# First hand-synchronised version of the graph-attention plus residual layer-norm kernel: prologue, masked-softmax pipeline over five engines, and epilogue

A Trainium2 kernel in raw Bass, reviewed for correctness before it was run.

## The reference

~~~python
import numpy as np
import jax
import jax.numpy as jnp
def _softmax(x, axis=-1):
    return jax.nn.softmax(x, axis=axis)
def _gelu(x):
    return jax.nn.gelu(x, approximate=True)
def _silu(x):
    return jax.nn.silu(x)
def _sigmoid(x):
    return jax.nn.sigmoid(x)
def _layernorm(x, axis=-1, eps=1e-5):
    m = jnp.mean(x, axis=axis, keepdims=True)
    v = jnp.var(x, axis=axis, keepdims=True)
    return (x - m) / jnp.sqrt(v + eps)
def _scatter_add(tgt, idx, src, axis=0):
    return tgt.at[idx].add(src)
def _segment_sum(src, seg, n):
    return jax.ops.segment_sum(src, seg, n)
kernel_name = 'mk_adj_resnorm_d1_adj_64_a9d521'
def setup_inputs(seed: int = 0):
    np.random.seed(seed)
    _w = jnp.asarray
    def _rec_inputs():
        import jax
        import jax.numpy as jnp
        _gk = jax.random.key(seed)
        x = -9.806e-05 + 1 * jax.random.normal(jax.random.fold_in(_gk, 1), (8192, 64), jnp.float32)
        _a = jax.random.bernoulli(jax.random.fold_in(_gk, 2), 0.000976562, (8192, 8192))
        adj = _a.astype(jnp.int32)
        return x, adj
    x, adj = _rec_inputs()
    def _L0_gnn_setup():
        import jax, jax.numpy as jnp
        import numpy as np
        ALPHA = 0.2
        NEG_BIG = -9000000000000000.0
        key = jax.random.key(seed)
        k1, k2, k3, k4, k5 = jax.random.split(key, 5)
        N, M, F_in, F_out = (8192, 8192, 64, 64)
        item_embs = jax.random.normal(k1, (N, F_in), dtype=jnp.float32)
        entity_embs = jax.random.normal(k2, (M, F_in), dtype=jnp.float32)
        adj = jax.random.randint(k3, (N, M), 0, 2, dtype=jnp.int32)
        W = jax.random.normal(k4, (F_in, F_out), dtype=jnp.float32)
        a = jax.random.normal(k5, (2 * F_out, 1), dtype=jnp.float32)
        return {'item_embs': item_embs, 'entity_embs': entity_embs, 'adj': adj, 'W': W, 'a': a}
    _L0_gnn_all = _L0_gnn_setup()
    _L0_gnn_in = {k: v for k, v in _L0_gnn_all.items() if k in ('entity_embs', 'W', 'a', )}
    del _L0_gnn_all
    return {
        "x": x,
        "adj": adj,
        "L0_gnn_entity_embs": _L0_gnn_in["entity_embs"],
        "L0_gnn_W": _L0_gnn_in["W"],
        "L0_gnn_a": _L0_gnn_in["a"],
    }
def reference(x, adj, L0_gnn_entity_embs, L0_gnn_W, L0_gnn_a):
    import jax
    import jax.numpy as jnp
    def _L0_gnn_ref(item_embs, entity_embs, adj, W, a):
        import jax, jax.numpy as jnp
        import numpy as np
        ALPHA = 0.2
        NEG_BIG = -9000000000000000.0
        F_out = W.shape[1]
        Wh = item_embs @ W
        We = entity_embs @ W
        a1 = a[:F_out, 0]
        a2 = a[F_out:, 0]
        scores = (Wh @ a1)[:, None] + (We @ a2)[None, :]
        e = jnp.where(scores > 0, scores, ALPHA * scores)
        e = jnp.where(adj > 0, e, NEG_BIG)
        attention = jax.nn.softmax(e, axis=1)
        entity_emb_weighted = attention @ entity_embs
        h_prime = entity_emb_weighted + item_embs
        return jax.nn.elu(h_prime)
    x = _layernorm(x + _L0_gnn_ref(x, L0_gnn_entity_embs, adj, L0_gnn_W, L0_gnn_a), axis=-1)
    return x
_drawn_inputs = setup_inputs
def setup_inputs(seed=0):
    import zlib
    import numpy as np
    out = dict(_drawn_inputs(seed))
    spreads = {}
    factors = {}
    for name, (base, spread) in spreads.items():
        noise = np.random.default_rng([zlib.crc32(name.encode()), seed]).standard_normal(out[name].shape)
        drawn = base * np.exp(spread * noise) if base else spread * noise
        out[name] = jnp.asarray(drawn.astype(out[name].dtype))
    for name, factor in factors.items():
        out[name] = (out[name] * factor).astype(out[name].dtype)
    return out
~~~

## The kernel

A first version; none has passed the check yet.

The kernel computes single-head graph attention, adds the residual, applies ELU and layer-normalises, in 16 super-blocks of 512 rows. Scores are built transposed, with entities on partitions: TensorE puts the row guard and the transposed adjacency mark into one of four PSUM banks, VectorE adds the leaky-ReLU part, and ScalarE takes the exponential. TensorE then forms the weighted sum while GpSimd accumulates the denominators. Adjacency is cast to bf16 by DMA and double-buffered, and the row maxima and guards of the next block are computed during the current one, with explicit semaphores and two initial credits for the ring buffers.

~~~python
import concourse.bass as bass
from concourse import mybir
from contextlib import ExitStack
def gat_resnorm_kernel(
    nc: bass.Bass,
    x: bass.AP,
    adj: bass.AP,
    ent: bass.AP,
    w: bass.AP,
    a: bass.AP,
    v_row_dram: bass.AP,
    out: bass.AP,
):
    fp32 = mybir.dt.float32
    bf16 = mybir.dt.bfloat16
    ALU = mybir.AluOpType
    ACT = mybir.ActivationFunctionType
    AX = mybir.AxisListType
    P = 128
    N, F = x.shape
    M = ent.shape[0]
    SB = 512
    NB = SB // P
    NS = N // SB
    NT = M // P
    NPAIR = NT // 2
    HALF = M // 2
    NH = M // HALF
    QC = 1024
    QB = HALF // QC
    NQ = NH * NB * QB
    LEAD = 4
    ALPHA = 0.2
    BIG = 2.0 ** 53
    EPS = 1e-5
    CREDIT = 2
    x_rows = x.rearrange("(n p) f -> p n f", p=P)
    out_rows = out.rearrange("(n p) f -> p n f", p=P)
    adj_rows = adj.rearrange("(n p) m -> p n m", p=P)
    ent_tiles = ent.rearrange("(t p) f -> p t f", p=P)
    ctx = ExitStack()
    with ctx:
        def sb(name, shape, dt):
            return ctx.enter_context(nc.sbuf_tensor(name, shape, dt))
        def pb(name, shape, dt):
            return ctx.enter_context(nc.psum_tensor(name, shape, dt))
        def sem(name):
            return ctx.enter_context(nc.semaphore(name))
        marks = [sb(f"marks{i}", [P, NB, M], bf16) for i in range(2)]
        v_bcast = sb("v_bcast", [P, M], fp32)
        ent_sb = sb("ent_sb", [P, NT, F], fp32)
        expo = sb("expo", [P, 2, SB], fp32)
        probs = sb("probs", [P, 2, 2, SB], fp32)
        dsum = sb("dsum", [P, 2, SB], fp32)
        w8_bcast = sb("w8_bcast", [P, 2, SB], fp32)
        hsum = sb("hsum", [P, SB], fp32)
        w8_diag = hsum
        x_sb = sb("x_sb", [P, NB, F], fp32)
        y_a = sb("y_a", [P, NB, F], fp32)
        y_b = sb("y_b", [P, NB, F], fp32)
        d_rows = sb("d_rows", [P, 2, SB], bf16)
        ident_f = sb("ident_f", [P, P], fp32)
        ident_b = sb("ident_b", [P, P], bf16)
        neg_ident = sb("neg_ident", [P, P], bf16)
        ones_b = sb("ones_b", [P, P], bf16)
        ones_f = sb("ones_f", [P, P], fp32)
        fold = sb("fold", [P, F], fp32)
        v_col = sb("v_col", [P, NT], fp32)
        nv8_col = sb("nv8_col", [P, NT], fp32)
        w_col = sb("w_col", [P, N // P], fp32)
        mean_ent = sb("mean_ent", [P, 1, F], fp32)
        w_cur = sb("w_cur", [P, NB], fp32)
        w8_cur = sb("w8_cur", [P, NB], fp32)
        vmax_part = sb("vmax_part", [P, NB, NH * QB], fp32)
        g_a = sb("g_a", [P, NB], fp32)
        g_b = sb("g_b", [P, NB], fp32)
        g_c = sb("g_c", [P, NB], fp32)
        d_parts = sb("d_parts", [P, NB, 3], bf16)
        e_a = sb("e_a", [P, NB, 1], fp32)
        e_b = sb("e_b", [P, NB, 1], fp32)
        e_flag = sb("e_flag", [P, NB, 1], fp32)
        e_rstd = sb("e_rstd", [P, NB, 1], fp32)
        zero = sb("zero", [P, 1, 1], fp32)
        minus_half = sb("minus_half", [P, NB, 1], fp32)
        early = marks[1][:, :, :].rearrange("p b m -> p (b m)").bitcast(fp32)
        x_all = early[:, 0:N // P * F].rearrange("p (n f) -> p n f", f=F)
        prod = early[:, 4096:8192].rearrange("p (n f) -> p n f", f=F)
        w_in = early[0:F, 8192:8192 + F]
        wT = early[0:F, 8320:8320 + F]
        a_in = early[0:F, 8448:8450]
        a_wide = early[0:F, 8576:8576 + 2 * P].rearrange("p (c n) -> p c n", c=2)
        wa = early[:, 8960:8960 + 2 * F].rearrange("p (c o f) -> p c o f", c=2, o=1)
        v_rows = early[0:NT, 9216:9216 + P]
        mean_w = early[:, 9472:9472 + P]
        exp_ps = [pb(f"exp_ps{i}", [P, SB], fp32) for i in range(LEAD)]
        h_ps = pb("h_ps", [P, SB], fp32)
        epi_ps = pb("epi_ps", [P, NB, P], fp32)
        misc_ps = epi_ps[:, :, :].rearrange("p b f -> p (b f)")
        junk_ps = pb("junk_ps", [P, QC], fp32)
        adj_loaded = [[[sem(f"adj_loaded{i}{h}{b}") for b in range(NB)] for h in range(NH)] for i in range(2)]
        const_loaded = sem("const_loaded")
        x_all_loaded = sem("x_all_loaded")
        ent_loaded = sem("ent_loaded")
        v_stored = sem("v_stored")
        v_bcast_loaded = sem("v_bcast_loaded")
        pool_const = sem("pool_const")
        pro_dve = sem("pro_dve")
        pro_pe = sem("pro_pe")
        marked = sem("marked")
        maxed = sem("maxed")
        guard_step = sem("guard_step")
        d_rows_ps_ready = sem("d_rows_ps_ready")
        d_rows_ready = sem("d_rows_ready")
        w8_diag_ready = sem("w8_diag_ready")
        w8_ps_ready = sem("w8_ps_ready")
        w8_ready = sem("w8_ready")
        masked = sem("masked")
        expo_ready = sem("expo_ready")
        exp_done = sem("exp_done")
        summed = sem("summed")
        pv_done = sem("pv_done")
        h_copied = sem("h_copied")
        epi_ready = sem("epi_ready")
        epi_step = sem("epi_step")
        elu_exp = sem("elu_exp")
        rstd_ready = sem("rstd_ready")
        x_loaded = sem("x_loaded")
        out_stored = sem("out_stored")
        PRO_V, PRO_X, PRO_DVE = 8, 10, 13
        NGUARD = 11
        NEPI = 16
        def step_columns(q):
            h, r = divmod(q, NB * QB)
            b, k = divmod(r, QB)
            return h, b, h * QB + k
        MARK_AT = [int(1.7 * q) for q in range(NQ)]
        MAX_AT = [t + 2 for t in MARK_AT]
        GUARD_AT = NT - 7
        assert MAX_AT[-1] < GUARD_AT
        block = ctx.enter_context(nc.Block())
        @block.sync
        def _(sp):
            sp.dma_start(w_in, w).then_inc(const_loaded, 16)
            for c in range(2):
                sp.dma_start(a_in[:, c:c + 1], a[c * F:(c + 1) * F, :]).then_inc(const_loaded, 16)
            sp.dma_start(ent_sb[:, :, :], ent_tiles).then_inc(ent_loaded, 16)
            sp.dma_start(x_all, x_rows).then_inc(x_all_loaded, 16)
            sp.wait_ge(pro_dve, PRO_V)
            sp.dma_start(v_row_dram, v_rows).then_inc(v_stored, 16)
            sp.wait_ge(v_stored, 16)
            sp.dma_start(v_bcast[:, :], v_row_dram.rearrange("t p -> (t p)").partition_broadcast(P))\
              .then_inc(v_bcast_loaded, 16)
            sp.dma_start(x_sb[:, :, :], x_rows[:, 0:NB, :]).then_inc(x_loaded, 16)
            def store(s):
                sp.wait_ge(epi_step, (s + 1) * NEPI)
                sp.dma_start(out_rows[:, bass.ds(s * NB, NB), :], y_b[:, :, :]).then_inc(out_stored, 16)
            with sp.Fori(0, NS - 1) as s:
                store(s)
                sp.dma_start(x_sb[:, :, :], x_rows[:, bass.ds((s + 1) * NB, NB), :]).then_inc(x_loaded, 16)
            store(NS - 1)
            sp.wait_ge(out_stored, 16 * NS)
        @block.gpsimd
        def _(pool):
            def load(s, par, h):
                for b in range(NB):
                    pool.dma_start(marks[par][:, b, h * HALF:(h + 1) * HALF],
                                   adj_rows[:, bass.ds(s * NB + b, 1), h * HALF:(h + 1) * HALF]
                                   .rearrange("p o m -> p (o m)")).then_inc(adj_loaded[par][h][b], 16)
            load(0, 0, 0)
            load(0, 0, 1)
            pool.memset(ident_f[:, :], 0.0).then_inc(pool_const, 1)
            pool.wait_ge(pool_const, 1)
            pool.affine_select(out=ident_f[:, :], in_=ident_f[:, :], compare_op=ALU.not_equal, fill=1.0,
                               base=0, pattern=[[-1, P]], channel_multiplier=1).then_inc(pool_const, 1)
            pool.memset(ones_f[:, :], 1.0).then_inc(pool_const, 1)
            pool.memset(mean_w, 1.0 / M).then_inc(pool_const, 1)
            pool.memset(ones_b[:, :], 1.0).then_inc(pool_const, 1)
            pool.memset(minus_half[:, :, :], -0.5).then_inc(pool_const, 1)
            pool.memset(zero[:, :, :], 0.0).then_inc(pool_const, 1)
            pool.memset(d_rows[:, :, :], 0.0).then_inc(pool_const, 1)
            pool.wait_ge(pro_dve, PRO_DVE)
            pool.wait_ge(v_stored, 16)
            load(1, 1, 0)
            def period(s, par, last=False, load_next=True, load_after=True, first=False):
                for pair in range(NPAIR):
                    g = s * NPAIR + pair
                    pool.wait_ge(exp_done, (g + 1) * 2 + CREDIT)
                    if pair == 0:
                        if not first:
                            pool.wait_ge(epi_ready, s)
                        pool.tensor_tensor(dsum[:, :, :], probs[:, 0, :, :],
                                           zero[:, :, :].broadcast_to([P, 2, SB]), ALU.add).then_inc(summed, 1)
                    else:
                        pool.wait_ge(summed, g + CREDIT)
                        pool.tensor_tensor(dsum[:, :, :], dsum[:, :, :], probs[:, pair % 2, :, :],
                                           ALU.add).then_inc(summed, 1)
                    if pair == 1 and load_next:
                        if not first:
                            pool.wait_ge(masked, s * NT)
                        load(s + 1, 1 - par, 1)
                    if pair == 17 and load_after:
                        pool.wait_ge(masked, s * NT + NT // 2)
                        load(s + 2, par, 0)
                    if pair == 12 and not first:
                        pool.wait_ge(epi_step, (s - 1) * NEPI + NEPI - 1)
                        pool.tensor_tensor(e_rstd[:, :, :], e_a[:, :, :], minus_half[:, :, :],
                                           ALU.pow).then_inc(rstd_ready, 1)
            pool.sem_inc(summed, CREDIT)
            period(0, 0, first=True)
            with pool.Fori(0, (NS - 4) // 2) as k:
                period(k * 2 + 1, 1)
                period(k * 2 + 2, 0)
            period(NS - 3, 1)
            period(NS - 2, 0, load_after=False)
            period(NS - 1, 1, load_next=False, load_after=False)
            pool.wait_ge(epi_step, (NS - 1) * NEPI + NEPI - 1)
            pool.tensor_tensor(e_rstd[:, :, :], e_a[:, :, :], minus_half[:, :, :],
                               ALU.pow).then_inc(rstd_ready, 1)
        @block.scalar
        def _(act):
            def mark(s, par, q):
                h, b, c = step_columns(q)
                if q % QB == 0:
                    act.wait_ge(adj_loaded[par][h][b], load_count(s, par))
                piece = marks[par][:, b, c * QC:(c + 1) * QC]
                nc.scalar.activation(piece, piece, ACT.Relu, scale=-BIG, bias=BIG).then_inc(marked, 1)
            def load_count(s, par):
                return (s - par) * 8 + 16
            def copy_d_rows(s, par):
                act.wait_ge(d_rows_ps_ready, s + 1)
                nc.scalar.activation(d_rows[0:3, par, :], misc_ps[0:3, :], ACT.Copy).then_inc(d_rows_ready, 1)
            def diag_w8(s):
                act.wait_ge(guard_step, s * NGUARD + 6)
                for b in range(NB):
                    ins = nc.scalar.activation(w8_diag[:, b * P:(b + 1) * P], ident_f[:, :], ACT.Copy,
                                               scale=w8_cur[:, b:b + 1])
                ins.then_inc(w8_diag_ready, 1)
            def copy_w8(s, par):
                act.wait_ge(w8_ps_ready, s + 1)
                nc.scalar.activation(w8_bcast[:, par, :], misc_ps[:, :], ACT.Copy).then_inc(w8_ready, 1)
            def copy_h(s):
                act.wait_ge(pv_done, (s + 1) * NPAIR + CREDIT)
                nc.scalar.activation(hsum[:, :], h_ps[:, :], ACT.Copy).then_inc(h_copied, 1)
            def exp_of_h(s):
                act.wait_ge(epi_step, s * NEPI + 8)
                nc.scalar.activation(y_b[:, :, :], y_b[:, :, :], ACT.Exp).then_inc(elu_exp, 1)
            def period(s, par, last=False, first=False):
                for t in range(NT):
                    g = s * NT + t
                    act.wait_ge(expo_ready, g + 1)
                    if t % 2 == 0:
                        act.wait_ge(pv_done, s * NPAIR + t // 2 + 1)
                        act.wait_ge(summed, s * NPAIR + t // 2 + 1)
                    nc.scalar.activation(probs[:, t // 2 % 2, t % 2, :], expo[:, t % 2, :], ACT.Exp,
                                         bias=v_col[:, t:t + 1]).then_inc(exp_done, 1)
                    if t == 1 and not first:
                        copy_h(s - 1)
                    if t == 18 and not first:
                        exp_of_h(s - 1)
                    if not last:
                        if t in MARK_AT:
                            mark(s + 1, 1 - par, MARK_AT.index(t))
                        if t == GUARD_AT + 1:
                            copy_d_rows(s + 1, 1 - par)
                            diag_w8(s + 1)
                        if t == GUARD_AT + 3:
                            copy_w8(s + 1, 1 - par)
            act.sem_inc(exp_done, CREDIT)
            for q in range(NQ):
                mark(0, 0, q)
            act.wait_ge(pool_const, 8)
            copy_d_rows(0, 0)
            diag_w8(0)
            copy_w8(0, 0)
            period(0, 0, first=True)
            with act.Fori(0, (NS - 2) // 2) as k:
                period(k * 2 + 1, 1)
                period(k * 2 + 2, 0)
            period(NS - 1, 1, last=True)
            copy_h(NS - 1)
            exp_of_h(NS - 1)
        @block.vector
        def _(dve):
            def chained(ins, semaphore, count):
                ins.then_inc(semaphore, 1)
                dve.wait_ge(semaphore, count)
            dve.wait_ge(pool_const, 8)
            nc.vector.tensor_copy(ident_b[:, :], ident_f[:, :]).then_inc(pro_dve, 1)
            nc.vector.tensor_scalar(neg_ident[:, :], ident_f[:, :], -1.0, None, ALU.mult).then_inc(pro_dve, 1)
            dve.wait_ge(const_loaded, 48)
            for c in range(2):
                ins = nc.vector.tensor_scalar(a_wide[:, c, :], ones_f[0:F, :], a_in[:, c:c + 1], None, ALU.mult)
            ins.then_inc(pro_dve, 1)
            dve.wait_ge(pro_pe, 1)
            nc.vector.tensor_copy(wT, misc_ps[0:F, 0:F]).then_inc(pro_dve, 1)
            dve.wait_ge(pro_pe, 2)
            chained(nc.vector.tensor_copy(wa[:, :, 0, :],
                                          misc_ps[:, 128:128 + 2 * F].rearrange("p (c f) -> p c f", c=2)),
                    pro_dve, 5)
            dve.wait_ge(ent_loaded, 16)
            chained(nc.vector.tensor_tensor(prod, ent_sb[:, :, :], wa[:, 1, :, :].broadcast_to([P, NT, F]), ALU.mult),
                    pro_dve, 6)
            chained(nc.vector.tensor_reduce(v_col[:, :], prod, AX.X, ALU.add), pro_dve, 7)
            dve.wait_ge(pro_pe, 3)
            nc.vector.tensor_copy(v_rows, epi_ps[0:NT, 0, :]).then_inc(pro_dve, 1)
            dve.wait_ge(x_all_loaded, 16)
            chained(nc.vector.tensor_tensor(prod, x_all, wa[:, 0, :, :].broadcast_to([P, N // P, F]), ALU.mult),
                    pro_dve, PRO_V + 1)
            chained(nc.vector.tensor_reduce(w_col[:, :], prod, AX.X, ALU.add), pro_dve, PRO_X)
            nc.vector.tensor_scalar(nv8_col[:, :], v_col[:, :], -(1.0 - ALPHA), None, ALU.mult).then_inc(pro_dve, 1)
            nc.vector.tensor_tensor(fold[:, :], ident_f[:, 0:F], ident_f[:, F:2 * F], ALU.add).then_inc(pro_dve, 1)
            dve.wait_ge(pro_pe, 4)
            chained(nc.vector.tensor_copy(mean_ent[:, 0, :], epi_ps[:, 1, 0:F]), pro_dve, PRO_DVE)
            dve.wait_ge(v_bcast_loaded, 16)
            def row_max(s, par, q):
                _, b, c = step_columns(q)
                nc.vector.tensor_tensor_reduce(out=junk_ps[:, :], in0=v_bcast[:, c * QC:(c + 1) * QC],
                                               in1=marks[par][:, b, c * QC:(c + 1) * QC], scale=1.0,
                                               scalar=-3.0e38, op0=ALU.subtract, op1=ALU.max,
                                               accum_out=vmax_part[:, b, c:c + 1]).then_inc(maxed, 1)
            def guard(s):
                n = s * NGUARD
                dve.wait_ge(maxed, (s + 1) * NQ)
                nc.vector.tensor_reduce(g_a[:, :], vmax_part[:, :, :], AX.X, ALU.max).then_inc(guard_step, 1)
                chained(nc.vector.tensor_copy(w_cur[:, :], w_col[:, bass.ds(s * NB, NB)]), guard_step, n + 2)
                chained(nc.vector.tensor_tensor(g_b[:, :], g_a[:, :], w_cur[:, :], ALU.add), guard_step, n + 3)
                chained(nc.vector.scalar_tensor_tensor(out=g_a[:, :], in0=g_b[:, :], scalar=ALPHA, in1=g_b[:, :],
                                                       op0=ALU.mult, op1=ALU.max), guard_step, n + 4)
                chained(nc.vector.scalar_tensor_tensor(out=g_b[:, :], in0=w_cur[:, :], scalar=ALPHA, in1=g_a[:, :],
                                                       op0=ALU.mult, op1=ALU.subtract), guard_step, n + 5)
                chained(nc.vector.tensor_scalar(w8_cur[:, :], w_cur[:, :], 1.0 - ALPHA, None, ALU.mult),
                        guard_step, n + 6)
                chained(nc.vector.tensor_copy(d_parts[:, :, 0], g_b[:, :]), guard_step, n + 7)
                chained(nc.vector.tensor_tensor(g_a[:, :], g_b[:, :], d_parts[:, :, 0], ALU.subtract),
                        guard_step, n + 8)
                chained(nc.vector.tensor_copy(d_parts[:, :, 1], g_a[:, :]), guard_step, n + 9)
                chained(nc.vector.tensor_tensor(g_c[:, :], g_a[:, :], d_parts[:, :, 1], ALU.subtract),
                        guard_step, n + 10)
                chained(nc.vector.tensor_copy(d_parts[:, :, 2], g_c[:, :]), guard_step, n + 11)
            def wide(col):
                return col.broadcast_to([P, NB, F])
            def end_a(s):
                n = s * NEPI
                h, den = epi_ps[:, :, 0:F], epi_ps[:, :, F:F + 1]
                dve.wait_ge(epi_ready, s + 1)
                chained(nc.vector.tensor_scalar(e_flag[:, :, :], den, 0.0, None, ALU.is_equal), epi_step, n + 1)
                chained(nc.vector.tensor_tensor(e_a[:, :, :], den, e_flag[:, :, :], ALU.add), epi_step, n + 2)
                chained(nc.vector.reciprocal(e_b[:, :, :], e_a[:, :, :]), epi_step, n + 3)
                nc.vector.tensor_tensor(y_a[:, :, :], h, wide(e_b[:, :, :]), ALU.mult).then_inc(epi_step, 1)
                if not (isinstance(s, int) and s == 0):
                    dve.wait_ge(out_stored, s * 16)
                chained(nc.vector.tensor_tensor(y_b[:, :, :], mean_ent[:, :, :].broadcast_to([P, NB, F]),
                                                wide(e_flag[:, :, :]), ALU.mult), epi_step, n + 5)
                chained(nc.vector.tensor_tensor(y_a[:, :, :], y_a[:, :, :], y_b[:, :, :], ALU.add), epi_step, n + 6)
                dve.wait_ge(x_loaded, (s + 1) * 16)
                chained(nc.vector.tensor_tensor(y_a[:, :, :], y_a[:, :, :], x_sb[:, :, :], ALU.add), epi_step, n + 7)
                chained(nc.vector.tensor_scalar(y_b[:, :, :], y_a[:, :, :], 0.0, None, ALU.min), epi_step, n + 8)
            def end_b(s):
                n = s * NEPI
                dve.wait_ge(elu_exp, s + 1)
                chained(nc.vector.scalar_tensor_tensor(out=y_a[:, :, :], in0=y_a[:, :, :], scalar=0.0,
                                                       in1=y_b[:, :, :], op0=ALU.max, op1=ALU.add), epi_step, n + 9)
                chained(nc.vector.scalar_tensor_tensor(out=y_a[:, :, :], in0=y_a[:, :, :], scalar=-1.0,
                                                       in1=x_sb[:, :, :], op0=ALU.add, op1=ALU.add), epi_step, n + 10)
                chained(nc.vector.tensor_reduce(e_a[:, :, 0], y_a[:, :, :], AX.X, ALU.add), epi_step, n + 11)
                chained(nc.vector.scalar_tensor_tensor(out=y_a[:, :, :], in0=wide(e_a[:, :, :]), scalar=-1.0 / F,
                                                       in1=y_a[:, :, :], op0=ALU.mult, op1=ALU.add), epi_step, n + 12)
                chained(nc.vector.tensor_tensor(y_b[:, :, :], y_a[:, :, :], y_a[:, :, :], ALU.mult), epi_step, n + 13)
                chained(nc.vector.tensor_reduce(e_b[:, :, 0], y_b[:, :, :], AX.X, ALU.add), epi_step, n + 14)
                chained(nc.vector.tensor_scalar(e_a[:, :, :], e_b[:, :, :], 1.0 / F, EPS, ALU.mult, ALU.add),
                        epi_step, n + 15)
            def end_c(s):
                n = s * NEPI
                dve.wait_ge(rstd_ready, s + 1)
                nc.vector.tensor_tensor(y_b[:, :, :], y_a[:, :, :], wide(e_rstd[:, :, :]), ALU.mult)\
                    .then_inc(epi_step, 1)
            def period(s, par, last=False, first=False):
                for t in range(NT):
                    g = s * NT + t
                    if t == 0:
                        dve.wait_ge(w8_ready, s + 1)
                    if not last and t in MAX_AT:
                        dve.wait_ge(marked, (s + 1) * NQ + MAX_AT.index(t) + 1)
                    dve.wait_ge(masked, g + 1)
                    dve.wait_ge(exp_done, g + 1)
                    nc.vector.scalar_tensor_tensor(out=expo[:, t % 2, :], in0=w8_bcast[:, par, :],
                                                   scalar=nv8_col[:, t:t + 1], in1=exp_ps[t % LEAD][:, :],
                                                   op0=ALU.max, op1=ALU.add).then_inc(expo_ready, 1)
                    if not first:
                        if t == 12:
                            end_a(s - 1)
                        if t == 20:
                            end_b(s - 1)
                        if t == 28:
                            end_c(s - 1)
                    if not last:
                        if t in MAX_AT:
                            row_max(s + 1, 1 - par, MAX_AT.index(t))
                        if t == GUARD_AT:
                            guard(s + 1)
            for q in range(NQ):
                dve.wait_ge(marked, q + 1)
                row_max(0, 0, q)
            guard(0)
            period(0, 0, first=True)
            with dve.Fori(0, (NS - 2) // 2) as k:
                period(k * 2 + 1, 1)
                period(k * 2 + 2, 0)
            period(NS - 1, 1, last=True)
            end_a(NS - 1)
            end_b(NS - 1)
            end_c(NS - 1)
        @block.tensor
        def _(pe):
            pe.wait_ge(pool_const, 8)
            pe.wait_ge(const_loaded, 48)
            nc.tensor.matmul(misc_ps[0:F, 0:F], w_in, ident_f[0:F, 0:F], start=True, stop=True).then_inc(pro_pe, 1)
            pe.wait_ge(pro_dve, 4)
            for c in range(2):
                mm = nc.tensor.matmul(misc_ps[:, 128 + c * F:128 + (c + 1) * F], a_wide[:, c, :], wT,
                                      start=True, stop=True)
            mm.then_inc(pro_pe, 1)
            pe.wait_ge(pro_dve, 7)
            nc.tensor.matmul(epi_ps[0:NT, 0, :], v_col[:, :], ident_f[:, :], start=True, stop=True)\
                .then_inc(pro_pe, 1)
            for t in range(NT):
                mm = nc.tensor.matmul(epi_ps[:, 1, 0:F], mean_w, ent_sb[:, t, :], start=(t == 0), stop=(t == NT - 1))
            mm.then_inc(pro_pe, 1)
            def mask(s, par, t, wait=True):
                if wait:
                    pe.wait_ge(expo_ready, s * NT + t - LEAD + 1)
                if t == 0:
                    pe.wait_ge(d_rows_ready, s + 1)
                bank = exp_ps[t % LEAD]
                nc.tensor.matmul(bank[:, :], ones_b[:, :], d_rows[:, par, :], start=True, stop=False)
                for b in range(NB):
                    mm = nc.tensor.matmul(bank[:, b * P:(b + 1) * P], marks[par][:, b, t * P:(t + 1) * P],
                                          neg_ident[:, :], start=False, stop=(b == NB - 1),
                                          skip_group_check=True)
                mm.then_inc(masked, 1)
            def weighted(s, pair):
                pe.wait_ge(exp_done, (s * NPAIR + pair + 1) * 2 + CREDIT)
                for i in range(2):
                    mm = nc.tensor.matmul(h_ps[i * F:(i + 1) * F, :], ent_sb[:, 2 * pair + i, :],
                                          probs[:, pair % 2, i, :], start=(pair == 0), stop=(pair == NPAIR - 1),
                                          skip_group_check=True)
                mm.then_inc(pv_done, 1)
            def guard_rows(s):
                pe.wait_ge(guard_step, s * NGUARD + 11)
                if not (isinstance(s, int) and s == 0):
                    pe.wait_ge(w8_ready, s)
                for b in range(NB):
                    mm = nc.tensor.matmul(misc_ps[0:3, b * P:(b + 1) * P], d_parts[:, b, :], ident_b[:, :],
                                          start=True, stop=True)
                mm.then_inc(d_rows_ps_ready, 1)
            def guard_w8(s):
                pe.wait_ge(d_rows_ready, s + 1)
                pe.wait_ge(w8_diag_ready, s + 1)
                nc.tensor.matmul(misc_ps[:, :], ones_f[:, :], w8_diag[:, :], start=True, stop=True)\
                    .then_inc(w8_ps_ready, 1)
            def turn(s):
                pe.wait_ge(h_copied, s + 1)
                pe.wait_ge(summed, (s + 1) * NPAIR + CREDIT)
                if not (isinstance(s, int) and s == 0):
                    pe.wait_ge(epi_step, s * NEPI)
                for b in range(NB):
                    nc.tensor.matmul(epi_ps[:, b, 0:F], hsum[:, b * P:(b + 1) * P], fold[:, :],
                                     start=True, stop=True)
                    for i in range(2):
                        mm = nc.tensor.matmul(epi_ps[:, b, F:F + 1], dsum[:, i, b * P:(b + 1) * P],
                                              ones_f[:, 0:1], start=(i == 0), stop=(i == 1))
                mm.then_inc(epi_ready, 1)
            def period(s, par, last=False, first=False):
                for t in range(NT):
                    if t + LEAD < NT:
                        mask(s, par, t + LEAD)
                    elif not last:
                        mask(s + 1, 1 - par, t + LEAD - NT)
                    if t % 2 == 1:
                        if t == 1 and not first:
                            pe.wait_ge(h_copied, s)
                        weighted(s, t // 2)
                    if t == 2 and not first:
                        turn(s - 1)
                    if not last and t == GUARD_AT + 1:
                        guard_rows(s + 1)
                    if not last and t == GUARD_AT + 2:
                        guard_w8(s + 1)
            pe.sem_inc(pv_done, CREDIT)
            pe.wait_ge(pro_dve, PRO_DVE)
            guard_rows(0)
            guard_w8(0)
            for t in range(LEAD):
                mask(0, 0, t, wait=False)
            period(0, 0, first=True)
            with pe.Fori(0, (NS - 2) // 2) as k:
                period(k * 2 + 1, 1)
                period(k * 2 + 2, 0)
            period(NS - 1, 1, last=True)
            turn(NS - 1)
_INS = ["x", "adj", "L0_gnn_entity_embs", "L0_gnn_W", "L0_gnn_a"]
def kernel(**inputs):
    import numpy as _np
    import concourse.bacc as _bacc
    from concourse import mybir as _mybir
    from concourse.bass_utils import run_bass_kernel_spmd as _run
    nc = _bacc.Bacc("TRN2", target_bir_lowering=False, num_devices=1)
    arrays, args = {}, []
    for name in _INS:
        a = _np.ascontiguousarray(inputs[name])
        arrays[f"in_{name}_dram"] = a
        args.append(nc.dram_tensor(f"in_{name}_dram", a.shape, _mybir.dt.from_np(a.dtype), kind="ExternalInput").ap())
    entities = inputs["L0_gnn_entity_embs"].shape[0]
    scratch = nc.dram_tensor("v_row_dram", (entities // 128, 128), _mybir.dt.float32, kind="Internal").ap()
    shape = tuple(inputs["x"].shape)
    out = nc.dram_tensor("out_0_dram", shape, _mybir.dt.float32, kind="ExternalOutput").ap()
    gat_resnorm_kernel(nc, *args, scratch, out)
    r = _run(nc, [arrays], core_ids=[0])
    return r.results[0]["out_0_dram"]
~~~

## The check

The check is the build for the chip, then a run in the instruction-level simulator with its race detector on. The run must end, and the outputs must be finite and agree with the reference within bounds. The ways it can end:

A. it passes
B. a data race: two accesses to the same memory (SBUF, PSUM or DRAM) that nothing orders, a PSUM bank conflict among them
C. a semaphore race: a wait that different increments can meet, or an increment or clear that is not ordered with a wait and can change what the wait sees
D. deadlock or hang: instructions wait on each other for ever, whether the build finds the cycle, the simulator stops, or the run times out
E. NaN or inf turns up in an output or on the way
F. wrong values: finite, but they differ from the reference by more than the check allows
G. a read of memory that was never written or still holds another tile's data, or an access out of bounds
H. the build refuses the kernel: no space, an operand or instruction that the hardware rules do not allow, or a check of the builder such as low-precision accumulation
I. the chip stops the program with an error

## The review, before the run

**PSUM space.** `exp_ps` takes four banks, `h_ps` one, `epi_ps` one (`misc_ps` is a view of it) and `junk_ps` two. All eight are used, so the shared `epi_ps`/`misc_ps` bank carries the most risk.

**The shared bank in the prologue.**
- W transpose: the write raises `pro_pe` to 1, VectorE copies `wT`, and PE waits for `pro_dve` 4. Ordered.
- `wa`: the write raises `pro_pe` to 2, VectorE copies, and PE waits for `pro_dve` 7. Ordered.
- `v_rows`: PE writes `epi_ps[0:NT, 0, :]` and raises `pro_pe` to 3. VectorE then runs `nc.vector.tensor_copy(v_rows, epi_ps[0:NT, 0, :])`, which raises `pro_dve` to 8.
- PE does not wait for that 8. It goes straight into 64 matmuls `nc.tensor.matmul(epi_ps[:, 1, 0:F], mean_w, ent_sb[:, t, :], ...)`.

The read covers columns 0–127 of partitions 0–63. The writes cover columns 128–191 of partitions 0–127. The bytes are disjoint, but bank and quadrants 0 and 1 are the same.

The Trainium skill's PSUM page says a TensorE write and a VectorE access to one bank and quadrant collide even at disjoint columns, so they must be ordered by bank. PE's next `pro_dve` wait is `PRO_DVE`, after all 64 matmuls. The copy is released by `pro_pe` 3, just as the 64 fp32 matmuls begin, so the two also overlap in time. A wait for `PRO_V` before the mean loop is missing. This place deserves the least trust.

**The shared bank in steady state.**
- `guard_rows` waits for `w8_ready` and `guard_step`; the latter follows `end_a`'s reads in VectorE order.
- `guard_w8` waits for `d_rows_ready`.
- `turn` comes after `copy_w8` through `w8_ready`, `expo_ready` and PE's `mask` wait. It also waits for the previous block's `epi_step`.

All are ordered.

**Other PSUM.** `mask` for tile g waits until expo g−4 is done, which matches four banks. `h_ps` is protected by `pv_done` and `h_copied`. Its two halves are in different quadrants, so their `start` flags do not clear each other. `junk_ps` is touched only by VectorE. Successive `row_max` writes to it have no completion wait, but nobody reads them.

**Ring buffers.** For pair G, ScalarE needs `pv_done` and `summed` at G+1. With two credits, pairs through G−2 are finished, which is right for two `probs` slots. `exp_done >= g + 1` likewise frees `expo[t % 2]`.

**Adjacency.** `load_count` gives 16 per visit. Half 1 waits for `masked` at s·64, and half 0 waits for s·64+32, exactly when tiles 0–31 are consumed. Loads cover blocks 0–15 once each. The prologue scratch in `marks[1]` is released by `pro_dve` 13 and `v_stored`.

**Counts.** `pool_const` reaches 8, `pro_dve` 13, `guard_step` 11 per block and `epi_step` 16 per block. GpSimd peels blocks 0, 13, 14 and 15 around six double trips; the other compute engines peel 0 and 15 around seven. All cover 16 blocks.

**Deadlock.** `MARK_AT` ends at 52, `MAX_AT` at 54, and the guard runs at 57. The chain through PE 58, ACT 58, PE 59 and ACT 60 asks for nothing later than itself. `turn` at t=2 releases GpSimd pair 0 before ScalarE needs it at t=4.

**Aliasing.** `w8_diag` shares `hsum`. `diag_w8` follows `epi_ready` through VectorE's guard, and the next `copy_h` follows `w8_ps_ready`.

**Numerics.** 0.2w + v + max(0.8w, −0.8v) equals the leaky score. Three bf16 parts carry d to about 24 bits. An empty row gives about 1.8e15 − 9.0e15, so exp is 0, the denominator is 0, and the flag selects the entity mean. No inf or NaN arises.

**Space and build.** SBUF comes to about 211.3 KB against about 212,800 usable bytes. Remaining build doubts are the float bias `BIG`, `ALU.pow` on GpSimd, and merging the size-one dimension in `"p o m -> p (o m)"`.

Chances: A 15%, B 63%, C 2%, D 4%, E 1%, F 3%, G 2%, H 9%, I 1%.

Forecast: B

## The result

The version failed with a data race.

~~~text
PsumBankConflict: PSUM bank conflict (core 0): DVE READ(epi_ps) and the earlier PE WRITE(epi_ps) both use PSUM bank 5, partitions 0-31, and nothing orders them: the earlier instruction is PE instruction #13 and engine DVE is only synchronized with PE instructions through #4. Two engines may not access one 2048-byte PSUM bank within the same 32-partition quadrant at the same time, reads included and whether or not their bytes overlap (here partitions 0-127 on PE and 0-63 on DVE): the bank is one single-ported RAM per partition and the hardware does not arbitrate. On trn2 the NEFF runs to completion and NRT reports TRAINIUM_NC_ERROR_TYPE_PSUM_COLLISION (NRT_EXEC_COMPLETED_WITH_ERR, code 1004), a colliding read can return corrupted data and a colliding Activation or DVE write is mostly dropped; measured for every pairing of a PE write, an Activation read or write and a DVE read or write in one block, clean across quadrants and across banks. Order the two with a semaphore wait, or put them on different banks. (neuron-cc's scheduler fences such pairs, in a pass concourse does not run; Tile serializes the accesses to each PSUM bank.)
Prior Instruction I-4518 :  PE Matmult out=[dt.float32@epi_ps_set+128:[[512, 128], [1, 64]]] in=[dt.float32@ent_sb_set+512:[[4096, 128], [1, 64]], dt.float32@marks1_set+9472:[[16384, 128], [1, 128]]] start_tensor_calc=False stop_tensor_calc=False tile_size=(128, 128) tile_position=(0, 0) 
Current Instruction I-2703 : DVE TensorCopy wait:S[pro_pe]>=3 out=[dt.float32@marks1_set+9216:[[16384, 64], [1, 128]]] in=[dt.float32@epi_ps_set:[[512, 64], [1, 128]]]  update:S[pro_dve]++1
~~~

## The repair

A later version passed the same check. Against the failing version:

~~~diff
--- before.py
+++ after.py
@@ -381,11 +381,14 @@
                         dve.wait_ge(w8_ready, s + 1)
                     if not last and t in MAX_AT:
                         dve.wait_ge(marked, (s + 1) * NQ + MAX_AT.index(t) + 1)
+                        dve.wait_ge(maxed, (s + 1) * NQ + MAX_AT.index(t))
                     dve.wait_ge(masked, g + 1)
                     dve.wait_ge(exp_done, g + 1)
                     nc.vector.scalar_tensor_tensor(out=expo[:, t % 2, :], in0=w8_bcast[:, par, :],
                                                    scalar=nv8_col[:, t:t + 1], in1=exp_ps[t % LEAD][:, :],
                                                    op0=ALU.max, op1=ALU.add).then_inc(expo_ready, 1)
+                    if not last and t in MAX_AT:
+                        row_max(s + 1, 1 - par, MAX_AT.index(t))
                     if not first:
                         if t == 12:
                             end_a(s - 1)
@@ -393,13 +396,12 @@
                             end_b(s - 1)
                         if t == 28:
                             end_c(s - 1)
-                    if not last:
-                        if t in MAX_AT:
-                            row_max(s + 1, 1 - par, MAX_AT.index(t))
-                        if t == GUARD_AT:
-                            guard(s + 1)
+                    if not last and t == GUARD_AT:
+                        guard(s + 1)
             for q in range(NQ):
                 dve.wait_ge(marked, q + 1)
+                if q:
+                    dve.wait_ge(maxed, q)
                 row_max(0, 0, q)
             guard(0)
             period(0, 0, first=True)
@@ -423,6 +425,7 @@
             pe.wait_ge(pro_dve, 7)
             nc.tensor.matmul(epi_ps[0:NT, 0, :], v_col[:, :], ident_f[:, :], start=True, stop=True)\
                 .then_inc(pro_pe, 1)
+            pe.wait_ge(pro_dve, PRO_V)
             for t in range(NT):
                 mm = nc.tensor.matmul(epi_ps[:, 1, 0:F], mean_w, ent_sb[:, t, :], start=(t == 0), stop=(t == NT - 1))
             mm.then_inc(pro_pe, 1)
@@ -432,10 +435,11 @@
                 if t == 0:
                     pe.wait_ge(d_rows_ready, s + 1)
                 bank = exp_ps[t % LEAD]
-                nc.tensor.matmul(bank[:, :], ones_b[:, :], d_rows[:, par, :], start=True, stop=False)
+                nc.tensor.matmul(bank[:, :], ones_b[:, :], d_rows[:, par, :], start=True, stop=True,
+                                 skip_group_check=True)
                 for b in range(NB):
                     mm = nc.tensor.matmul(bank[:, b * P:(b + 1) * P], marks[par][:, b, t * P:(t + 1) * P],
-                                          neg_ident[:, :], start=False, stop=(b == NB - 1),
+                                          neg_ident[:, :], start=False, stop=True,
                                           skip_group_check=True)
                 mm.then_inc(masked, 1)
             def weighted(s, pair):
~~~

## Which parts matter

Each of these was run through the same check:

- only the part of the repair at lines 426 to 426 (from `for t in range(NT):`) of the failing version: failed with a data race ("RaceCondition: Single-core race (core 0) / WRITE(junk_ps) without proper synchronization with prior op WRITE(junk_ps) which is DVE instruction #15, but this WRITE is only synchronized with DVE instructions through #14. / Prior Instruction I-2716 : DVE TENSOR_TENSOR_REDUCE_SUB_MAX wait:S[marked]>=1 out=[dt.float32@junk_ps_set:[[1024, 128], [1, 1024]], dt.float32@vmax_part_set:[[32, 128], [1, 1]]] in=[dt.float32@v_bcast_set:[[8192, 128], [1, 1024]], dt.bfloat16@marks0_set:[[32768, 128], [1, 1024]], -300000000000000000000000000000000000000, 1] isa_opcode=17")
- the repair without its part at lines 384 to 384 (from `dve.wait_ge(masked, g + 1)`) of the failing version: failed with a data race ("RaceCondition: Single-core race (core 0) / WRITE(junk_ps) without proper synchronization with prior op WRITE(junk_ps) which is DVE instruction #93, but this WRITE is only synchronized with DVE instructions through #91. / Prior Instruction I-2843 : DVE TENSOR_TENSOR_REDUCE_SUB_MAX out=[dt.float32@junk_ps_set:[[1024, 128], [1, 1024]], dt.float32@vmax_part_set:[[32, 128], [1, 1]]] in=[dt.float32@v_bcast_set:[[8192, 128], [1, 1024]], dt.bfloat16@marks1_set:[[32768, 128], [1, 1024]], -300000000000000000000000000000000000000, 1] isa_opcode=174 verify=True op_n")
- the repair without its part at lines 389 to 389 (from `if not first:`) of the failing version: deadlocked ("DeadlockException: Deadlock detected! / simulate(): machine quiescent with 42 timeline(s) still parked — deadlock: /   core 0 I-122: parked on SemWait { wait: SyncWait { sync_type: semaphore, id: 134, ant_name: Some("exp_done"), wait_mode: sem_ge_imm, wait_value: Some(6), wait_reg: None }, receive_overhead_ns: 8 }")
- the repair without its part at lines 396 to 403 (from `if not last:`) of the failing version: failed with a data race ("RaceCondition: Single-core race (core 0) / WRITE(junk_ps) without proper synchronization with prior op WRITE(junk_ps) which is DVE instruction #15, but this WRITE is only synchronized with DVE instructions through #14. / Prior Instruction I-2716 : DVE TENSOR_TENSOR_REDUCE_SUB_MAX wait:S[marked]>=1 out=[dt.float32@junk_ps_set:[[1024, 128], [1, 1024]], dt.float32@vmax_part_set:[[32, 128], [1, 1]]] in=[dt.float32@v_bcast_set:[[8192, 128], [1, 1024]], dt.bfloat16@marks0_set:[[32768, 128], [1, 1024]], -300000000000000000000000000000000000000, 1] isa_opcode=17")
- only the part of the repair at lines 384 to 384 (from `dve.wait_ge(masked, g + 1)`) of the failing version: failed with a data race, as before
- only the part of the repair at lines 389 to 389 (from `if not first:`) of the failing version: failed with a data race, as before

## Why

**The fault.** In the prologue PE transposes `v_col` into `epi_ps[0:NT, 0, :]` and raises `pro_pe` to 3. It then goes straight into this loop:

`nc.tensor.matmul(epi_ps[:, 1, 0:F], mean_w, ent_sb[:, t, :], ...)`

The same `pro_pe` 3 releases VectorE's `nc.vector.tensor_copy(v_rows, epi_ps[0:NT, 0, :])`. The copy signals `pro_dve` 8, but PE next waits for `pro_dve` at `PRO_DVE`, which is 13 and comes after the loop. Nothing orders the copy against the 64 mean matmuls.

**How the message comes about.** PE's matmuls are #1 for W, #2 and #3 for `wa`, #4 for the `v_rows` transpose, and then #5 for t=0. So #13 is t=8. The printed operand `ent_sb_set+512` agrees, since 8 × 64 = 512. "Only synchronized with PE instructions through #4" is what `wait:S[pro_pe]>=3` gives. The bytes are disjoint: columns 0–127 are read and 128–191 are written. But `epi_ps` is one bank, and partitions 0–63 are common to both.

**The line that removes it.** This is `pe.wait_ge(pro_dve, PRO_V)` before the loop. The eighth `pro_dve` increment is the one on that copy, so PE writes the bank again only after the read has finished. That is a real order, so it cures the fault. Run alone, this line made the `epi_ps` message give way to a later one. The parts at 384 or 389 alone failed with a data race "as before".

**A second fault behind it.** Every `row_max` writes the whole of `junk_ps`, and no wait for `maxed` separates consecutive writes within a block. Counting VectorE's prologue gives #14 for the `mean_ent` copy and #15 for the first `row_max`. The second `row_max` is then synchronised only through #14.

- The prologue needs `if q: dve.wait_ge(maxed, q)`. Without the part at 396–403 the #15 message stays. That part also removes the old `row_max` call, but the prologue race concerns only the wait.
- Inside the periods, `dve.wait_ge(maxed, (s + 1) * NQ + MAX_AT.index(t))` is needed. Without it the message names #93 against #91. The prior instruction reads `v_bcast` and `marks1` at offset 0, so it is `row_max(1, 1, 0)` at t=2. The next `row_max` comes at t=3, where `exp_done >= 4` proves only the `expo` of t=1. Both numbers fit if each `row_max` counts as two instructions.

These waits make the writes ordered. No run shows that the unordered writes changed a value.

**The deadlock in one arm.** Without the part at 389, no `row_max` call is left in the periods. In VectorE's code the wait for `maxed` at t=3 stands before the `expo` of t=3. It wants 33, and the prologue supplies only 32. ScalarE therefore never reaches its fourth exponential, and `exp_done` stays below 2 + 4 = 6. GpSimd's pair 1 waits for 6; the message does not name the engine. This arm shows that 389 and the removal belong together. It does not show that moving `row_max` ahead of `end_a` was needed.

**Not settled.** The change of `stop` and `skip_group_check` in `mask` has no arm of its own. It is unrelated to either race message, and whether the check would refuse the old flags was not run. The move of `row_max` with its wait but in the old place was also not run. No arm drops only the 426 line.

## On a chip

The `epi_ps` fault can do harm: the Trainium skill's PSUM page says a TensorE write and a VectorE read overlapping in one bank and quadrant raise `PSUM_COLLISION` (status 1004) and can corrupt the read, here `v_rows` and from it `v_bcast`. For `junk_ps` nothing shown establishes harm: one engine writes it, nothing reads it, and each `accum_out` goes to its own column of `vmax_part`.

## The review in hindsight

The review named the fault, the bank, the two instructions and the repair line: "A wait for `PRO_V` before the mean loop is missing." What decided it was treating ownership by bank and quadrant and then looking for PE's next `pro_dve` wait.

It has one real flaw that the runs show. It cleared `junk_ps` with "Successive `row_max` writes to it have no completion wait, but nobody reads them." That assumes a write after a write by one engine is safe when the data is unused. The check refuses it, and this was the next failure once the first was fixed. The code already showed the risk: the prologue calls `row_max` 32 times in a row into the same `junk_ps[:, :]`, with only `marked` waits between them, while most other dependent VectorE steps go through `chained`. The review saw the missing wait and stated it, then excused it by use instead of listing it as a second case of B.

## What to carry to other kernels

When several prologue results share one PSUM bank, check that each write by one engine waits for the other engine's last access to that bank and quadrant, even at disjoint columns; a wait in the other direction alone is not enough. In hand-synchronised code, treat a scratch output that nobody reads as a buffer too: consecutive writes to it by VectorE, as to `junk_ps` here, need a completion wait or an explicit drain under this race detector. After finding one race, keep going, because the first message can hide the next.
